# A change to a kernel

A Trainium2 kernel in raw Bass. Each change is traced through the code before it is run; then its result is given, and at the end why.

## The inputs

The reference program's inputs, by name, type and shape:

~~~text
x: float32 [3125, 128]
src: int32 [53125]
dst: int32 [53125]
edge_type_16: int32 [53125]
edge_type_32: int32 [53125]
L0_gnn_self_weight: float32 [128, 128]
L0_gnn_bases: float32 [2, 128, 128]
L0_gnn_base_weights: float32 [16, 2]
L1_gnn_basis: float32 [2, 4, 128, 128]
L1_gnn_comp: float32 [2, 32, 4]
L1_gnn_loop_w: float32 [2, 128, 128]
L1_gnn_bias: float32 [2, 128]
L2_gnn_W: float32 [128, 128]
L2_gnn_b: float32 [128]
L3_gnn_Wq: float32 [128, 128]
L3_gnn_bq: float32 [128]
L3_gnn_Wk: float32 [128, 128]
L3_gnn_bk: float32 [128]
L3_gnn_Wv: float32 [128, 128]
L3_gnn_bv: float32 [128]
~~~

## The kernel

This version passes the check below. Parts that the changes do not touch are left out, as marked.

~~~python
import math
from collections import namedtuple
from contextlib import ExitStack
import concourse.bass as bass
from concourse import mybir
F32 = mybir.dt.float32
BF16 = mybir.dt.bfloat16
F16 = mybir.dt.float16
I32 = mybir.dt.int32
ALU = mybir.AluOpType
ACT = mybir.ActivationFunctionType
AX_X = mybir.AxisListType.X
P = 128
N = 3125
E = 53125
D = 128
NT = 25
NP = NT * P
EC = 416
EP = EC * P
R16, R32 = 16, 32
NCO = 10
HEADS, HD = 8, 16
GR = 2
NG = EC // GR
W = 24
BMAX = NP + 8
AGW = BMAX + W
GRING = 40
GP = GRING // GR
SRING = 4
PB = 3
CSTEP = 8
NSTEP = EC // CSTEP
LEAD = 12
LOADS = 32
HALF = NG // 2
RING = 512
SLAB = RING + W
HI_CUT = (0, 13, NT)
KEYS = NT * W
OHS = 4
PAIRS = (NT + 1) // 2
ZLAG = 12
DB = 512
DBLK = math.ceil(NP / DB)
AB = 3
QS = 3
# ... lines 49 to 54 stand in the diff
TPARTS = math.ceil(KB / TK)
QC = 4
NQ = EC // QC
WA = 40
QR = 3
NSW = 164
KRING = 64
KQ = KRING // QC
QRING = 8
OH1 = 5
VRING = 3
OR = 3
AGA = BMAX + WA
T_ROW = KB * (P + 1)
T_FUT = T_ROW + KB * 2 * (CB + 1)
T_TAB = T_FUT + HEADS * (KB + 1)
T_W = T_TAB + NSW * 4
def ready(t, size):
    share = min(1.0, P * (t + 1) / N)
    return min(EP // size, math.ceil((share * E + 5 * math.sqrt(E * share * (1 - share))) / size) + 1)
READY = [ready(t, GR * P) for t in range(NT)]
TILE_AT = {r: t for t, r in enumerate(READY)}
READY4 = [ready(t, QC * P) for t in range(NT)]
POST_AT = [math.ceil(r / 4) + 1 for r in READY4]
PAIR_READY = [READY[min(2 * p + 1, NT - 1)] for p in range(PAIRS)]
def room(b):
# ... lines 81 to 87 stand in the diff
    DENSE_AT.setdefault(slot, []).append((n, t, j))
    DENSE_NO[t, j] = n
PAD_DST = 4095
LOW = -1.0e30
EPS = 1e-5
C_ID = 0
C_I = C_ID + P
C_REL = C_I + NSW
C_EPS = C_REL + 1
C_ONE = C_EPS + 1
C_SL = C_ONE + P
C_SF = C_SL + P
C_LIM = C_SF + P
C_LIM4 = C_LIM + NG
C_ROOM = C_LIM4 + NQ
C_W = C_ROOM + NG
def constants():
    import numpy as np
    c = np.zeros((P, C_W), np.float32)
    r = np.arange(P)
    c[:, C_ID:C_ID + P] = np.eye(P)
    c[:, C_I:C_I + NSW] = np.arange(NSW)
    k = r % 64
    c[:, C_REL] = np.where(k < R16, k, np.where(k < R16 + R32, k - R16, -1))
    c[:, C_EPS] = EPS
    c[:, C_ONE:C_ONE + P] = 1.0
    same_head = (r[:, None] % HEADS) == (r[None, :] % HEADS)
    c[:, C_SL:C_SL + P] = same_head & (r[:, None] // HEADS == CB - 1)
    c[:, C_SF:C_SF + P] = -1.0 * (same_head & (r[:, None] // HEADS == 0))
    c[:, C_ROOM:C_ROOM + NG] = [room(b) for b in range(NG)]
    for t in range(NT):
        if READY[t] < NG:
            c[:, C_LIM + READY[t]] = P * (t + 1)
        if READY4[t] < NQ:
            c[:, C_LIM4 + READY4[t]] = P * (t + 1)
    return c
def pickers():
    import numpy as np
    c = np.zeros((NSTEP, NSTEP // 4, P), np.float32)
    for j in range(NSTEP // 4):
        c[4 * j, j, 0:R16] = 1
        c[4 * j + 1, j, 64:64 + R16] = 1
        c[4 * j + 2, j, R16:R16 + R32] = 1
        c[4 * j + 3, j, 64 + R16:64 + R16 + R32] = 1
    return c.reshape(NSTEP, -1)
def bc(ap, axis, n):
    ap = ap.unsqueeze(axis)
    return ap.broadcast_to([*ap.shape[:axis], n, *ap.shape[axis + 1:]])
Engines = namedtuple("Engines", "sync gpsimd tensor scalar vector")
def program(nc, a, out):
    ctx = ExitStack()
    def sb(name, shape, dt=F32):
        return ctx.enter_context(nc.sbuf_tensor(name, shape, dt))
    def dram(name, shape, dt=F32):
        return nc.dram_tensor(name, shape, dt).ap()
    with ctx:
        d = {
            "h": dram("h_d", [4 * NP, D]),
            "A": dram("A_d", [NT, P, NP], BF16),
            "q": dram("q_d", [NP + WA, QR * D], BF16),
            "kv": dram("kv_d", [NP, 2 * D]),
        }
        con = sb("con", [P, C_W])
# ... lines 151 to 154 left out
        XH = sb("XH", [P, 2 * NT, D])
        XA = XH[:, 0:NT]
# ... lines 157 to 159 left out
        s_arr = [ctx.enter_context(nc.semaphore(f"s_arr{k}")) for k in range(GP)]
        with ExitStack() as mid:
            sums = sum_layers(nc, mid, a, d, con, dst_s, base4, n_f, ns_i, XH, idx, shared, cont, s_arr)
        att, wiped = attention(nc, ctx, out, d, con, dst_s, base4, ns_i, XH, idx, shared, cont, s_arr)
        with nc.Block() as block:
# ... lines 165 to 177 left out
            def _(act):
                sums.scalar(act, wiped)
# ... lines 180 to 194 left out
def sum_layers(nc, ctx, a, d, con, dst_s, base4, n_f, ns_i, XH, idx, shared, cont, s_arr):
    def sb(name, shape, dt=F32):
        return ctx.enter_context(nc.sbuf_tensor(name, shape, dt))
    def psum(name, shape):
        return ctx.enter_context(nc.psum_tensor(name, shape, F32))
    def sem(name):
        return ctx.enter_context(nc.semaphore(name))
    ident = con[:, C_ID:C_ID + P]
    ones_row = con[0:1, C_ONE:C_ONE + P]
    iota = con[:, C_I:C_I + W]
    agg = sb("agg", [P, 4, AGW])
    G = sb("G", [P, GRING, D])
# ... lines 207 to 229 left out
    S = sb("S", [P, SRING * GR, 4 * W])
# ... lines 231 to 233 left out
    q_s = sb("q_s", [P, QS, QR, D], BF16)
    q_r = sb("q_r", [P, 2, 2, D])
    q_z = sb("q_z", [WA, QR * D], BF16)
# ... lines 237 to 240 left out
    w_lin = sb("w_lin", [P, D])
# ... lines 242 to 251 left out
    XA, H = XH[:, 0:NT], XH[:, NT:2 * NT]
# ... lines 253 to 259 left out
    A_s = work[:, 0:AB * NP // 2].bitcast(BF16).rearrange("p (b n) -> p b n", b=AB)
    aggT = work[:, AB * NP // 2:AB * NP // 2 + NP]
    w_3 = 3 * QG * D
    q_f = work[:, 0:w_3].rearrange("p (g t d) -> p g t d", g=3, d=D)
    q_p = work[:, w_3:w_3 + NT * QR * D // 2].bitcast(BF16).rearrange("p (t s d) -> p t s d", t=NT, d=D)
    b_lin, b_kv = b_all[:, 0:D], b_all[:, 2 * D:4 * D]
# ... lines 266 to 275 left out
    later, back, width = (q_s[:, k].rearrange("p s d -> p (s d)").bitcast(F32)[:, 0:NSW] for k in range(3))
# ... lines 277 to 292 left out
    p_g = psum("p_g", [P, PB, 512])
# ... lines 294 to 297 left out
    X_C = P
    s_idx, s_dst, s_typ, s_con, s_ww, s_b = (sem(f"s_{k}") for k in ("idx", "dst", "typ", "con", "ww", "b"))
    s_runs, s_iota, s_fl, s_part, s_tb = (sem(f"s_{k}") for k in ("runs", "iota", "fl", "part", "tb"))
# ... lines 301 to 311 left out
    s_y0, s_y, s_bs, s_ba, s_std, s_rs, s_done = (sem(f"s_{k}") for k in ("y0", "y", "bs", "ba", "std", "rs", "done"))
    s_hot, s_bmm, s_bad, s_fold, s_spill, s_zero = (sem(f"s_{k}") for k in ("hot", "bmm", "bad", "fold", "spill", "zero"))
    s_ast = [sem(f"s_ast{k}") for k in range(2)]
    s_A = [sem(f"s_A{k}") for k in range(AB)]
    s_dm, s_da = sem("s_dm"), sem("s_da")
    s_step, s_tab, s_wide, s_pen, s_wipe, s_row = (
# ... lines 318 to 320 left out
    s_q = [sem(f"s_q{k}") for k in range(6)]
# ... lines 322 to 329 left out
    L = [
        Layer(0, a["x"], idx, "res", 2, 0, [w_bases[:, b, :] for b in range(2)], w_self[:], None, XA, XA, END),
        Layer(1, d["h"][0:NP, :], idx, "tanh", 4, 2, [w_basis[:, 0, b, :] for b in range(4)], w_loop[:, 0, :],
# ... lines 333 to 336 left out
    def tile_at(i):
        return TILE_AT.get(i)
# ... lines 339 to 348 left out
    def pair_place(p):
        first = 2 * P * p
        width = min(2 * P, NP - first)
        return slice(first % RING, first % RING + width), slice(first, first + width)
# ... lines 353 to 367 left out
    def sync(sp):
# ... lines 369 to 371 left out
        sp.dma_start(last_b, a["last"].partition_broadcast(P)).then_inc(s_dst, 16)
# ... lines 373 to 386 left out
        def store_pair(l, p):
            here, there = pair_place(p)
            sp.wait_ge(s_bad, pair_adds(l, p))
            if (n := sum(q % 2 == 1 and q < p for q in pairs_of(l))) > 0:
                sp.wait_ge(s_fold, n)
            sp.dma_start(d["A"][:, :, there].rearrange("s p n -> p s n"), slab[:, :, here]).then_inc(s_ast[p % 2], 16)
        def load_counts(t):
            if t >= AB:
                sp.wait_ge(s_dm, DENSE_NO[t - AB, DBLK - 1] + 1)
            sp.dma_start(A_s[:, t % AB, :], d["A"][t]).then_inc(s_A[t % AB], 16)
        def rows_of(region):
            return region.rearrange("(t p) d -> p t d", p=P)
        def sums_body(l):
            region = d["h"][l.n * NP:(l.n + 1) * NP, :]
            if l.n == 0:
                sp.dma_start(XA[:], rows_of(a["x"])).then_inc(s_xin, 16)
            work_at = sorted([(READY[t] + 10, 0, t) for t in range(NT)] + [(pair_slot(l, p), 1, p) for p in pairs_of(l)])
            for _, kind, k in work_at:
                if kind == 0:
                    store_rows(l, k, region)
                else:
                    store_pair(l, k)
                if l.n == 1 and kind == 0 and k in (8, 14):
                    spare = 2 if k == 8 else 3
                    sp.dma_start(d["h"][spare * NP:(spare + 1) * NP, :], a["x"]).then_inc(s_fill, 16)
            sp.wait_ge(s_st, 16 * NT)
            if l.n == 1:
                sp.wait_ge(s_fill, 32)
            for k in range(2):
                if (n := sum(p % 2 == k for p in pairs_of(l))) > 0:
                    sp.wait_ge(s_ast[k], 16 * n)
        def last_body():
            l = L[2]
            for t in range(AB):
                load_counts(t)
            sp.wait_ge(s_it, 7)
            res_at = sp.value_load(offs_i[0:1, 0:1], min_val=0, max_val=2 * NP)
            out_at = sp.value_load(offs_i[0:1, 1:2], min_val=2 * NP, max_val=3 * NP)
            before = d["h"][bass.ds(res_at, NP), :]
            for t in range(NT):
                sp.dma_start(XA[:, t, :], before[t * P:(t + 1) * P, :]).then_inc(s_xin, 16)
            region = d["h"][bass.ds(out_at, NP), :]
            for t in range(NT):
# ... lines 430 to 435 stand in the diff
                n = min(2, NT - 2 * u)
                rows = d["kv"][2 * u * P:(2 * u + n) * P, :].rearrange("(t p) e -> p t e", p=P)
                sp.wait_ge(s_kv, u + 1)
                sp.dma_start(rows, kv_s[:, u % 3, 0:n, :]).then_inc(s_kvst[u % 3], 16)
            for t in range(NT):
                sp.wait_ge(s_q[5], t // QG + 1)
                sp.dma_start(d["q"][t * P:(t + 1) * P, :], q_p[:, t].rearrange("p s d -> p (s d)")).then_inc(s_qst, 16)
            sp.wait_ge(s_qst, 16 * NT)
        passes(sp, npass, turn, lambda: sums_body(L[0]))
        sp.wait_ge(s_qz, 1)
        sp.dma_start(d["q"][NP:, :], q_z[:]).then_inc(s_qzd, 16)
        sp.wait_ge(s_qzd, 16)
        passes(sp, npass, turn, lambda: sums_body(L[1]))
        passes(sp, iterations(sp), turn, last_body)
        post_body()
        pass_end(sp, turn)
    def gpsimd(pool):
        turn = pool.alloc_register("turn_pool")
        pool.reg_mov(turn, 0)
        count = pool.alloc_register("npass_pool")
        pool.reg_mov(count, 1)
        pool.wait_ge(s_idx, 16)
        def body(l):
            if l.n == 2:
                pool.wait_ge(s_it, 4)
            for c in range(EC):
                g = c // GR
                if g >= GP and c % (4 * GR) == 0:
                    pool.wait_ge(s_mm, g - GP + 4)
                pool.indirect_dma_start(G[:, c % GRING, :], None, l.table,
                                        bass.IndirectOffsetOnAxis(ap=l.places[:, c:c + 1], axis=0)
                                        ).then_inc(s_arr[g % GP], 16)
        def post_body():
            pool.dma_start(runs_flat, a["runs"]).then_inc(s_dT, 16)
            pool.dma_start(ends[:, 0], a["clast"].partition_broadcast(1)).then_inc(s_rows, 16)
            pool.dma_start(ends[:, 1], a["cfirst"].partition_broadcast(1)).then_inc(s_rows, 16)
            pool.dma_start(bends, a["bends"].partition_broadcast(P)).then_inc(s_rows, 16)
            pool.wait_ge(s_dT, 16)
            for n in range(TPARTS):
                ks = slice(n * TK, min((n + 1) * TK, KB))
                pool.tensor_copy(steps[:, ks], runs[:, ks]).then_inc(s_step, 1)
                pool.wait_ge(s_step, n + 1)
                pool.tensor_tensor(jumps[:, ks], steps[:, ks, 1:P + 2], steps[:, ks, 0:P + 1], ALU.subtract).then_inc(s_tab, 1)
# ... lines 479 to 487 left out
        for k in range(3):
            pool.wait_ge(s_kvst[k], 16 * len(range(k, DUOS, 3)))
# ... lines 490 to 492 left out
    def tensor(pe):
# ... lines 494 to 504 left out
        def coef_sum(s, turned):
# ... lines 506 to 510 left out
            for j in range(4):
                for k in range(3):
                    last = pe.matmul(p_xt[:, X_C + j * 2 * NCO:X_C + (j + 1) * 2 * NCO],
                                     oht[:, s % 2, j * P:(j + 1) * P], wsplit[:, k, :], start=(k == 0), stop=(k == 2))
            last.then_inc(s_cmm, 1)
        def sums(l, g, landed):
# ... lines 517 to 521 left out
            for k in range(GR):
                c = g * GR + k
                last = pe.matmul(p_g[:, g % PB, 0:width], G[:, c % GRING, :], S[:, c % (SRING * GR), 0:width],
                                 start=(k == 0), stop=(k == GR - 1))
            last.then_inc(s_mm, 1)
        def counts(b, half):
# ... lines 528 to 531 left out
            for k in range(GR):
                slot = (b * GR + k) % OHS
                last = pe.matmul(p_d[:, 1 + half, 0:(hi - lo) * W], lows[:, slot, :], keys[:, slot, lo * W:hi * W],
                                 start=(k == 0), stop=(k == GR - 1))
            last.then_inc(s_bmm, 1)
# ... lines 537 to 544 left out
        def product(l, t):
            pe.wait_ge(s_added, READY[t])
            pe.wait_ge(s_xtc, t + 1)
            if t > 0:
                pe.wait_ge({"res": s_y, "tanh": s_done, "tanh_res": s_tanh}[l.kind], t)
            rows = slice(t * P, (t + 1) * P)
            for b in range(l.nb):
                pe.matmul(p_o[:, 0:D], agg[:, b, rows], l.weights[b], start=(b == 0), stop=False)
            last = pe.matmul(p_o[:, 0:D], xt_s[:, t % 2, :], l.self_term, start=False, stop=(l.bias is None))
            if l.bias is not None:
                last = pe.matmul(p_o[:, 0:D], ones_row, l.bias, start=False, stop=True)
            last.then_inc(s_o, 1)
        def dense(n, t, j):
            cols = slice(j * DB, min((j + 1) * DB, NP))
            width = cols.stop - cols.start
            if j == 0:
                pe.wait_ge(s_q[4], t + 1)
                pe.wait_ge(s_A[t % AB], 16 * (t // AB + 1))
            if n >= 3:
                pe.wait_ge(s_da, n - 2)
            for k in range(QR):
                last = pe.matmul(p_d[:, n % 3, 0:width], q_s[:, t % QS, k, :], A_s[:, t % AB, cols], start=(k == 0),
                                 stop=(k == QR - 1))
            last.then_inc(s_dm, 1)
        def sums_body(l):
            here = pe.snap(turn, min_val=0, max_val=1000)
            landed = [here * (16 * GR * len(range(k, NG, GP))) for k in (0, GP - 1)]
            if l.n == 2:
                pe.wait_ge(s_it, 19)
            coefs = turned = 0
            for i in range(-LEAD, l.end):
                if l.n == 0:
                    if (s := step_at(i + 12)) is not None:
                        coef_pick(s)
                    if (s := step_at(i + 8)) is not None:
                        coef_sum(s, turned)
                        coefs = s + 1
                if 0 <= i < NG:
                    sums(l, i, landed)
                if l.n < 2 and 0 <= i - 2 < NG:
                    counts((i - 2) // 2, i % 2)
                if (t := tile_at(i + 2)) is not None:
                    transposed(l, t, coefs)
                    turned = t + 1
                if (t := tile_at(i - 2)) is not None:
                    product(l, t)
# ... lines 591 to 602 stand in the diff
            pe.wait_ge(s_done, u + 1)
            if u >= 1:
                pe.wait_ge(s_xtc, u)
            for j in range(min(2, NT - 2 * u)):
                last = pe.transpose(p_xt[:, j * D:(j + 1) * D], XA[:, 2 * u + j, :], ident)
            last.then_inc(s_xtr, 1)
        def table_rows(n):
            ks = slice(n * TK, min((n + 1) * TK, KB))
            pe.wait_ge(s_tab, n + 1)
            if n > 0:
                pe.wait_ge(s_pen, n)
            pe.matmul(p_o[:, 0:(ks.stop - ks.start) * (P + 1)], spread[:].rearrange("p c h -> p (c h)"),
                      jumps[:, ks].rearrange("p k e -> p (k e)"), start=True, stop=True).then_inc(s_wide, 1)
        def keys_values(u):
            pe.wait_ge(s_xtc, u + 1)
            if u >= 3:
                pe.wait_ge(s_kv, u - 2)
            for j in range(min(2, NT - 2 * u)):
                last = pe.matmul(p_d[:, u % 3, j * 2 * D:(j + 1) * 2 * D], H[:, 2 * u + j, :], w_qkv[:, D:3 * D],
                                 start=True, stop=True)
            last.then_inc(s_pkv, 1)
        def queries(g):
            if g < 3:
                pe.wait_ge(s_kv, DUOS - 2 + g)
            else:
                pe.wait_ge(s_q[0], g - 2)
            for j in range(min(QG, NT - g * QG)):
                last = pe.matmul(p_d[:, (DUOS + g) % 3, j * D:(j + 1) * D], H[:, g * QG + j, :], w_qkv[:, 0:D],
# ... lines 631 to 640 stand in the diff
                    last_transposed(u)
                if 0 <= u - 3 < TPARTS:
                    table_rows(u - 3)
            for g in range(QGROUPS):
                queries(g)
        passes(pe, npass, turn, lambda: sums_body(L[0]))
        passes(pe, npass, turn, lambda: sums_body(L[1]))
        passes(pe, iterations(pe), turn, lambda: sums_body(L[2]))
        post_body()
        pass_end(pe, turn)
    def scalar(act, wiped):
        act.dma_start(con[:], a["con"]).then_inc(s_con, 16)
        for w, name in ((w_self, "w_self"), (w_bases, "w_bases"), (w_basis, "w_basis"), (w_loop, "w_loop"),
                        (w_lin, "w_lin"), (w_qkv, "w_qkv"), (b_rows, "b_rows")):
            act.dma_start(w[:], a[name]).then_inc(s_ww, 16)
        act.dma_start(b_all[:], a["b_rows"][0, 2 * D:6 * D].partition_broadcast(P)).then_inc(s_ball, 16)
        turn = act.alloc_register("turn_act")
        act.reg_mov(turn, 0)
        act.wait_ge(s_con, 16)
        npass = loops(act)
        def coef_out(s):
            act.wait_ge(s_cmm, s + 1)
            act.activation(coef[:, s * CSTEP:(s + 1) * CSTEP, :].rearrange("p c f -> p (c f)"),
                           p_xt[:, X_C:X_C + CSTEP * NCO], ACT.Copy).then_inc(s_cf, 1)
        def copy_transposed(t, used):
            act.wait_ge(s_xtr, t + 1)
            if t >= 2:
                act.wait_ge(used, t - 1)
            act.activation(xt_s[:, t % 2, :], p_xt[:, 0:D], ACT.Copy).then_inc(s_xtc, 1)
        def tanh(l, t):
            act.wait_ge(s_o, t + 1)
            if l.kind == "tanh":
                act.activation(l.x_out[:, t, :], p_o[:, 0:D], ACT.Tanh).then_inc(s_done, 1)
            else:
                if t >= 2:
                    act.wait_ge(s_y, t - 1)
                act.activation(act_o[:, t % 2, :], p_o[:, 0:D], ACT.Tanh)
                act.activation(act_r[:, t % 2, :], p_o[:, 0:D], ACT.Relu, scale=Z).then_inc(s_tanh, 1)
        def deviation(t):
            act.wait_ge(s_ba, t + 1)
            if t >= 2:
                act.wait_ge(s_rs, t - 1)
            act.activation(std[:, t % 2, :], mv[:, t % 2, 1:2], ACT.Sqrt, bias=con[:, C_EPS:C_EPS + 1],
                           scale=1.0).then_inc(s_std, 1)
        def deviations(u):
            n = min(2, NT - 2 * u)
            two = slice(u % 2 * 2, u % 2 * 2 + n)
            act.wait_ge(s_ba, u + 1)
            if u >= 2:
                act.wait_ge(s_rs, u - 1)
            act.activation(std[:, two, 0], mv[:, two, 1], ACT.Sqrt, bias=con[:, C_EPS:C_EPS + 1], scale=1.0).then_inc(s_std, 1)
        def last_copy(u):
            n = min(2, NT - 2 * u)
            act.wait_ge(s_xtr, u + 1)
# ... lines 695 to 704 stand in the diff
            act.wait_ge(s_wide, n + 1)
            act.activation(pen[:, ks], p_o[:, 0:(ks.stop - ks.start) * (P + 1)].rearrange("p (k e) -> p k e", e=P + 1),
                           ACT.Copy, scale=LOW).then_inc(s_pen, 1)
        def part(g, k):
            tiles = slice(g * QG, min((g + 1) * QG, NT))
            act.wait_ge(s_q[2 * k], g + 1)
            act.activation(q_p[:, tiles, k, :], q_f[:, g % 3, 0:tiles.stop - tiles.start, :],
                           ACT.Copy).then_inc(s_q[2 * k + 1], 1)
        def sums_body(l):
            if l.n == 2:
                act.wait_ge(s_it, 9)
                act.activation(agg[:].rearrange("p b n -> p (b n)"), agg[:].rearrange("p b n -> p (b n)"), ACT.Copy,
                               scale=KEEP).then_inc(s_keep, 1)
            for i in range(-LEAD, l.end):
                if l.n == 0 and (s := step_at(i + 7)) is not None:
                    coef_out(s)
                if (t := tile_at(i + 1)) is not None:
                    copy_transposed(t, s_o)
                if l.kind != "res" and (t := tile_at(i - 3)) is not None:
                    tanh(l, t)
                if l.kind != "tanh" and (t := tile_at(i - 4)) is not None:
                    deviation(t)
        def post_body():
            for u in range(DUOS):
                deviations(u)
                last_copy(u)
                wipe(u)
                if 0 <= u - 3 < TPARTS:
                    chunk_tables(u - 3)
            for i in range(QGROUPS + 2):
                for k in range(3):
                    if 0 <= i - k < QGROUPS:
                        part(i - k, k)
        passes(act, npass, turn, lambda: sums_body(L[0]))
        act.wait_ge(s_ball, 16)
        act.activation(b_q, b_q, ACT.Copy, scale=float(HD) ** -0.5).then_inc(s_bq, 1)
        act.activation(agg[:].rearrange("p b n -> p (b n)"), bc(con[:, C_ONE:C_ONE + 1], 2, 4 * AGW)[:, 0], ACT.Copy,
                       scale=0.0).then_inc(s_clr, 1)
        passes(act, npass, turn, lambda: sums_body(L[1]))
        passes(act, iterations(act), turn, lambda: sums_body(L[2]))
        post_body()
        pass_end(act, turn)
    def vector(dve):
# ... lines 748 to 750 left out
        dve.tensor_tensor(rel_0[:].rearrange("p (g k) -> p g k", k=GR), dst_s[:].rearrange("p (g k) -> p g k", k=GR),
                          bc(base_b[:], 2, GR), ALU.subtract).then_inc(s_prep, 1)
# ... lines 753 to 756 left out
        dve.tensor_tensor(late_r, base_b[:], con[:, C_LIM:C_LIM + NG], ALU.is_lt).then_inc(s_np, 1)
# ... lines 758 to 773 left out
        dve.tensor_copy(spread[:], bc(con[0:CB, C_ID:C_ID + CB], 2, HEADS))
# ... lines 775 to 785 left out
        dve.tensor_tensor(full_r, base_b[:], con[:, C_ROOM:C_ROOM + NG], ALU.is_gt).then_inc(s_fl, 1)
# ... lines 787 to 811 left out
        n_w, sweeps = n_f[:, 2:3], con[:, C_I:C_I + NSW]
# ... lines 813 to 815 left out
        dve.tensor_tensor(late4[:], base4[:], con[:, C_LIM4:C_LIM4 + NQ], ALU.is_lt).then_inc(s_n4, 1)
# ... lines 817 to 835 left out
        dve.scalar_tensor_tensor(tab[:, :, 1], later, float(NP), width, ALU.mult, ALU.max)
# ... lines 837 to 844 left out
        def coef_eq(s):
# ... lines 846 to 848 left out
            dve.tensor_scalar(oht[:, s % 2, :], p_a[:], con[:, C_REL:C_REL + 1], None,
                              ALU.is_equal).then_inc(s_eq, 1)
        def factors(l, g):
# ... lines 852 to 857 left out
            for k in range(GR):
                c = c0 + k
                last = dve.scalar_tensor_tensor(S[:, slot + k, 0:l.nb * W].rearrange("p (b w) -> p b w", w=W),
                                                bc(iota, 1, l.nb), rel[:, c:c + 1],
                                                bc(coef[:, c, l.f0:l.f0 + l.nb], 2, W), ALU.is_equal, ALU.mult)
            last.then_inc(s_S, 1)
        def add(l, g):
# ... lines 865 to 876 left out
            dve.tensor_tensor(place, place, p_g[:, g % PB, 0:l.nb * W].rearrange("p (b w) -> p b w", w=W),
# ... lines 878 to 913 left out
        def residual(l, t):
            if t == 0:
                dve.wait_ge(s_xin, 16 if l.n == 0 else 16 * NT)
            if l.kind == "tanh_res":
                dve.wait_ge(s_tanh, t + 1)
                dve.scalar_tensor_tensor(y[:, t % 2, :], act_o[:, t % 2, :], M1, XA[:, t, :], ALU.mult,
                                         ALU.add).then_inc(s_y0, 1)
                dve.wait_ge(s_y0, t + 1)
# ... lines 922 to 940 left out
        def split(t, step, values, n, after):
            r, row = q_r[:, t % 2], q_s[:, t % QS]
            if step == 0:
                dve.wait_ge(after, n)
                dve.tensor_copy(row[:, 0, :], values).then_inc(s_q[0], 1)
                return
            dve.wait_ge(s_q[step - 1], t + 1)
# ... lines 948 to 955 left out
            ins.then_inc(s_q[step], 1)
        def dense_add(n, t, j):
            cols = slice(j * DB, min((j + 1) * DB, NP))
            width = cols.stop - cols.start
            dve.wait_ge(s_dm, n + 1)
            if t == 0:
                dve.tensor_copy(aggT[:, cols], p_d[:, n % 3, 0:width]).then_inc(s_da, 1)
                return
            dve.wait_ge(s_da, DENSE_NO[t - 1, j] + 1)
            dve.tensor_tensor(aggT[:, cols], aggT[:, cols], p_d[:, n % 3, 0:width], ALU.add).then_inc(s_da, 1)
        def iteration_start():
# ... lines 967 to 969 left out
            dve.tensor_scalar(GOF, Z, float(NP), float(NP), ALU.mult, ALU.add).then_inc(s_it, 1)
# ... lines 971 to 973 left out
            dve.tensor_scalar(offs_i[:, 0:1], Z[0:1], 2.0 * NP, None, ALU.mult).then_inc(s_it, 1)
            dve.tensor_scalar(offs_i[:, 1:2], Z[0:1], float(NP), 2.0 * NP, ALU.mult, ALU.add).then_inc(s_it, 1)
# ... lines 976 to 984 left out
            dve.tensor_scalar(wz[:], w_lin[:], Z, None, ALU.mult).then_inc(s_it, 1)
# ... lines 986 to 993 left out
        def sums_body(l):
            for i in range(-LEAD, l.end):
# ... lines 996 to 1002 left out
                    if 0 <= i < NG:
                        one_hots(l, i)
                    if 0 <= i - 4 < NG:
                        count_add(l, (i - 4) // 2, i % 2)
                    pair_events(l, i)
                if l.kind != "tanh":
                    if (t := tile_at(i - 5)) is not None:
                        inverse(t)
                        normalise(t)
                    if (t := tile_at(i - 4)) is not None:
                        residual(l, t)
                        statistics(t)
                        moments(t)
                if l.n == 2:
                    for n, t, j in DENSE_AT.get(i - 1, []):
                        dense_add(n, t, j)
                    for step in range(5):
                        if (t := tile_at(i - SPLIT_LAG[step])) is not None:
                            if step == 0 and t >= QS:
                                dve.wait_ge(s_dm, DENSE_NO[t - QS, DBLK - 1] + 1)
                            split(t, step, XA[:, t, :], t + 1, s_done)
                if l.n < 2 and i == NG + 2:
                    dve.tensor_scalar(rel[:], rel[:], -float(W), None, ALU.add).then_inc(s_it, 1)
                    dve.tensor_scalar(base_w[:], base_w[:], float(W), float(BMAX), ALU.add,
                                      ALU.min).then_inc(s_it, 1)
        def row_tables(n):
            if n == 0:
                dve.memset(shared[0:1, T_ROW:T_TAB], LOW)
                dve.wait_ge(s_rows, 48)
                ins = dve.tensor_tensor(cont[:], bends[:, 0], bends[:, 1], ALU.is_equal)
            elif n == 1:
                ins = dve.tensor_tensor(eq_r[:, 0], ends[:, 0, 0:EC], ends[:, 0, 1:EC + 1], ALU.is_equal)
            elif n == 2:
                ins = dve.tensor_tensor(eq_r[:, 1], ends[:, 1, 0:EC], ends[:, 1, 1:EC + 1], ALU.is_equal)
            elif n == 3:
                ins = dve.tensor_tensor(eq_f, ends[:, 1, 0:EC:CB], ends[:, 1, CB:EC + 1:CB], ALU.is_equal)
            elif n == 4:
                dve.wait_ge(s_row, 4)
                ins = dve.tensor_scalar(pen_r[:, :, 0, 1:CB + 1], eq_r[:, 0].rearrange("p (k c) -> p k c", c=CB), -1.0,
                                        -LOW, ALU.add, ALU.mult)
            elif n == 5:
                ins = dve.tensor_scalar(pen_r[:, :, 1, 0:CB], eq_r[:, 1].rearrange("p (k c) -> p k c", c=CB), -1.0,
                                        -LOW, ALU.add, ALU.mult)
# ... lines 1046 to 1051 stand in the diff
            tiles = slice(2 * u, 2 * u + n)
# ... lines 1053 to 1059 stand in the diff
            dve.wait_ge(s_y, u + 1)
            for j in range(n):
                last = dve.bn_stats(bn6[:, two.start + j, :], y[:, two.start + j, :])
            last.then_inc(s_bs, 1)
            dve.wait_ge(s_bs, u + 1)
            for j in range(n):
                last = dve.bn_aggr(mv[:, two.start + j, :], bn6[:, two.start + j, :])
            last.then_inc(s_ba, 1)
        def last_back(u, aside):
            n = min(2, NT - 2 * u)
            two = slice(u % 2 * 2, u % 2 * 2 + n)
            dve.wait_ge(s_std, u + 1)
            dve.reciprocal(rstd[:, two, :], std[:, two, :]).then_inc(s_rs, 1)
            dve.wait_ge(s_rs, u + 1)
            for j in range(n):
                t, k = 2 * u + j, two.start + j
                last = dve.tensor_scalar(XH[:, t:t + NT + 1, :][:, bass.ds(aside, 1), :].rearrange("p a d -> p (a d)"),
                                         y[:, k, :], mv[:, k, 0:1], rstd[:, k, :], ALU.subtract, ALU.mult)
            last.then_inc(s_done, 1)
        def keys_values(u):
            n = min(2, NT - 2 * u)
            dve.wait_ge(s_pkv, u + 1)
            if u >= 3:
                dve.wait_ge(s_kvst[u % 3], 16 * (u // 3))
            dve.tensor_tensor(kv_s[:, u % 3, 0:n, :], p_d[:, u % 3, 0:n * 2 * D].rearrange("p (t d) -> p t d", t=n),
                              bc(b_kv, 1, n), ALU.add).then_inc(s_kv, 1)
        def scaled(g):
            n = min(QG, NT - g * QG)
            dve.wait_ge(s_pq, g + 1)
            if g >= 3:
                dve.wait_ge(s_q[5], g - 2)
            dve.scalar_tensor_tensor(q_f[:, g % 3, 0:n, :], p_d[:, (DUOS + g) % 3, 0:n * D].rearrange("p (t d) -> p t d", d=D),
                                     float(HD) ** -0.5, bc(b_q, 1, n), ALU.mult, ALU.add).then_inc(s_q[0], 1)
        def rest(g, k):
            n = min(QG, NT - g * QG)
            dve.wait_ge(s_q[2 * k - 1], g + 1)
            part = q_f[:, g % 3, 0:n, :]
# ... lines 1097 to 1105 stand in the diff
                    last_back(u, aside)
                if 1 <= u < 8:
                    row_tables(u - 1)
            dve.wait_ge(s_bq, 1)
            for i in range(QGROUPS + 2):
                if i < QGROUPS:
                    scaled(i)
                for k in (1, 2):
                    if 0 <= i - k < QGROUPS:
                        rest(i - k, k)
        def pass_close():
            dve.reg_add(turn, turn, 1)
            dve.wait_ge(s_end, dve.snap(turn, min_val=1, max_val=1000) * 4)
            dve.nop(nofuse=True)
            dve.sem_clear(per_pass)
            dve.sem_inc(s_go, 1)
        for l in L[0:2]:
            dve.tensor_copy(rel[:], rel_0[:]).then_inc(s_lay, 1)
            dve.tensor_copy(base_w[:], base_b[0:1, :]).then_inc(s_lay, 1)
            dve.wait_ge(s_lay, 2 + 2 * l.n)
            with dve.Fori(0, npass):
                sums_body(l)
                dve.wait_ge(s_it, 2)
                dve.wait_ge(s_bad, 2 * HALF)
                pass_close()
        with dve.Fori(0, iterations(dve)):
# ... lines 1132 to 1137 stand in the diff
        post_body()
        pass_close()
        return gathered
    return Engines(sync, gpsimd, tensor, scalar, vector)
def attention(nc, ctx, out, d, con, dst_s, base4, ns_i, XH, idx, shared, cont, s_arr):
    def sb(name, shape, dt=F32):
        return ctx.enter_context(nc.sbuf_tensor(name, shape, dt))
    def psum(name, shape):
        return ctx.enter_context(nc.psum_tensor(name, shape, F32))
    def sem(name):
        return ctx.enter_context(nc.semaphore(name))
    ident = con[:, C_ID:C_ID + P]
    iota = con[:, C_I:C_I + WA]
    one = con[0:1, C_ONE:C_ONE + 1]
    pen, pen_r, pen_f, tab = tables(shared)
    G = sb("G2", [P, KRING, 2 * D])
    agg = sb("agg2", [P, 2, AGA])
    SC = sb("SC", [P, EC, HEADS])
    cur = sb("cur", [P, 4])
    q_off = sb("q_off", [1, NQ], I32)
    base_w = sb("base_w2", [1, NQ], I32)
    rel = sb("rel2", [P, EC])
    idb = sb("idb", [P, P], BF16)
    oh1 = sb("oh1", [P, OH1, CB, WA])
    ohn = sb("ohn", [P, 2, CB, QR * WA], BF16)
    oht = sb("oht2", [QR * WA, QRING, QC * P], BF16)
    QW = sb("QW", [QR * WA, QRING, D], BF16)
    x3, prod = XH[:, 0:NT], XH[:, NT:NT + CB]
    hs = sb("hs", [P, CB, HEADS])
    FB = sb("FB", [P, 2, P])
    R0 = sb("R0", [1, 2, HEADS, CB + 1])
    R1 = sb("R1", [1, 2, HEADS, CB + 1])
    R2 = sb("R2", [1, 2, P])
    pen_b = sb("pen_b", [1, 2, 2, HEADS, CB + 1])
    RB = sb("RB", [1, HEADS, KB + 1])
    fut = sb("fut", [1, 2, HEADS, KB + 1])
    ic = sb("ic", [P, 2])
    M = sb("M", [P, 2, P])
    Dt = sb("Dt", [P, P])
    pT = sb("pT", [P, P])
    ps = sb("ps", [P, 2, CB, HEADS])
    al = sb("al", [P, 2])
    PV = sb("PV", [P, VRING, QC, D])
# ... lines 1181 to 1199 left out
    s_fb, s_rows, s_r0, s_pen, s_scan, s_carry, s_r2, s_cols, s_ic, s_fb2, s_m, s_d = (
        sem(f"a_{k}") for k in ("fb", "rows", "r0", "pen", "scan", "carry", "r2", "cols", "ic", "fb2", "m", "d"))
# ... lines 1202 to 1229 left out
    def sync(sp):
# ... lines 1231 to 1234 left out
        def window(q):
            if q % QRING == 0:
                sp.load(regs, q_off[0:1, q:q + QRING])
            off = sp.snap(regs[q % QRING], min_val=0, max_val=NP)
            if q >= QRING:
                sp.wait_ge(s_qe, q - QRING + 1)
            sp.dma_start(QW[:, q % QRING, :], d["q"][bass.ds(off, WA), :].rearrange("n (s d) -> (n s) d", s=QR)).then_inc(s_qw[q % QRING], 16)
# ... lines 1242 to 1268 left out
    def tensor(pe):
# ... lines 1270 to 1276 left out
        def one_hot_rows(q):
# ... lines 1278 to 1281 left out
            for c in range(QC):
                last = pe.matmul(p_oh[0:QR * WA, c * P:(c + 1) * P], ohn[:, k % 2, j * QC + c, :], idb[:],
                                 start=True, stop=True)
            last.then_inc(s_oh, 1)
        def queries(q):
# ... lines 1287 to 1290 left out
            for c in range(QC):
                last = pe.matmul(p_qe[:, q % 2, c * D:(c + 1) * D], oht[:, q % QRING, c * P:(c + 1) * P],
                                 QW[:, q % QRING, :], start=True, stop=True)
            last.then_inc(s_qe, 1)
# ... lines 1295 to 1305 left out
        def difference(k):
            pe.wait_ge(s_m, k + 1)
            pe.matmul(p_sm[:, X_DIF:X_DIF + 1], con[:, C_SL:C_SL + P], M[:, (k - 1) % 2, P - 1:P], start=True,
                      stop=False)
            pe.matmul(p_sm[:, X_DIF:X_DIF + 1], con[:, C_SF:C_SF + P], M[:, k % 2, 0:1], start=False,
# ... lines 1311 to 1317 left out
        def window_sums(q):
# ... lines 1319 to 1326 left out
            for c in range(QC):
                last = pe.matmul(p_w[0:HEADS, q % 2, WA:2 * WA], ps[:, k % 2, j * QC + c, :],
                                 oh1[:, k % OH1, j * QC + c, :], start=(c == 0), stop=(c == QC - 1))
            last.then_inc(s_mm, 1)
# ... lines 1331 to 1334 left out
        def output_t(t):
            nodes = slice(t * P, (t + 1) * P)
# ... lines 1337 to 1344 left out
            pe.matmul(p_po(t)[:, X_OUT + P:X_OUT + P + HEADS], agg[0:HEADS, 1, nodes], con[0:HEADS, C_ID:C_ID + HEADS],
# ... lines 1346 to 1385 left out
    def scalar(act):
# ... lines 1387 to 1391 left out
        def thrice(q):
# ... lines 1393 to 1396 left out
            chunks = slice(j * QC, (j + 1) * QC)
            act.activation(ohn[:, k % 2, chunks].rearrange("p c (w s) -> p c w s", s=QR),
                           bc(oh1[:, k % OH1, chunks], 3, QR), ACT.Copy).then_inc(s_ohn, 1)
        def one_hot_copy(q):
# ... lines 1401 to 1403 left out
            act.activation(oht[:, q % QRING, :], p_oh[0:QR * WA, :], ACT.Copy).then_inc(s_ohc, 1)
        def rows_copy(k):
            act.wait_ge(s_rows, k + 1)
            act.activation(R0[0:1, 0, :, 1:CB + 1], p_sm[0:1, 0:P].rearrange("p (c h) -> p h c", h=HEADS), ACT.Copy)
            act.activation(R0[0:1, 1, :, 0:CB], p_sm[0:1, P:2 * P].rearrange("p (c h) -> p h c", h=HEADS),
                           ACT.Copy).then_inc(s_r0, 1)
        def penalties(k):
            if k >= 2:
                act.wait_ge(s_scan, k - 1)
            act.activation(pen_b[0:1, k % 2], bc(pen_r[0:1, k], 2, HEADS), ACT.Copy).then_inc(s_pen, 1)
        def rows_ordered(k):
            act.wait_ge(s_scan, k + 1)
            act.activation(R2[0:1, 0].rearrange("p (c h) -> p h c", h=HEADS), R1[0:1, 0, :, 0:CB], ACT.Copy)
            act.activation(R2[0:1, 1].rearrange("p (c h) -> p h c", h=HEADS), R1[0:1, 1, :, 1:CB + 1],
                           ACT.Copy).then_inc(s_r2, 1)
        def columns_copy(k):
            act.wait_ge(s_cols, k + 1)
            act.activation(ic[:], p_sm[:, X_COL:X_COL + 2], ACT.Copy).then_inc(s_ic, 1)
# ... lines 1422 to 1424 left out
        def weights_copy(k):
# ... lines 1426 to 1428 left out
            act.activation(ps[:, k % 2].rearrange("p c h -> p (c h)"), p_bk[:, 0:P], ACT.Copy).then_inc(s_ps, 1)
# ... lines 1430 to 1432 left out
        def deviation(t):
# ... lines 1434 to 1436 left out
            act.activation(std[:, t % 2, :], mv[:, t % 2, 1:2], ACT.Sqrt, bias=con[:, C_EPS:C_EPS + 1],
                           scale=1.0).then_inc(s_std, 1)
        def body():
            act.wait_ge(s_lay, 1)
            act.activation(agg[:], agg[:], ACT.Copy, scale=cur[:, 2:3]).then_inc(s_keep, 1)
# ... lines 1442 to 1469 left out
    def vector(dve, turn_sums):
# ... lines 1471 to 1478 left out
        def sweep_start():
# ... lines 1480 to 1482 left out
            dve.tensor_scalar(q_off[:], base4[0:1, :], cur[0:1, 1:2], float(NP), ALU.add, ALU.min).then_inc(s_lay, 1)
            dve.tensor_scalar(base_w[:], base4[0:1, :], cur[0:1, 0:1], float(BMAX), ALU.add,
                              ALU.min).then_inc(s_lay, 1)
            dve.scalar_tensor_tensor(rel[:].rearrange("p (q c) -> p q c", c=QC),
                                     dst_s[:].rearrange("p (q c) -> p q c", c=QC), cur[:, 0:1],
                                     bc(base4[:], 2, QC), ALU.subtract, ALU.subtract).then_inc(s_lay, 1)
# ... lines 1489 to 1496 left out
        def one_hots(k):
# ... lines 1498 to 1500 left out
            for j in range(4):
                c = k * CB + j * QC
                dve.tensor_tensor(oh1[:, k % OH1, j * QC:(j + 1) * QC, :], bc(iota, 1, QC),
                                  bc(rel[:, c:c + QC], 2, WA), ALU.is_equal).then_inc(s_oh1, 1)
# ... lines 1505 to 1528 left out
        def row_max(k):
# ... lines 1530 to 1538 left out
            last = dve.tensor_copy(RB[0:1, :, k], R1[0:1, 1, :, 0])
            if k + 1 < KB:
                dve.tensor_copy(R0[0:1, 0, :, 0], R1[0:1, 0, :, CB])
                last = dve.tensor_copy(R0[0:1, 1, :, CB], fut[0:1, 1, :, k + 2])
            last.then_inc(s_carry, 1)
# ... lines 1544 to 1554 left out
        def values(q):
# ... lines 1556 to 1559 left out
            dve.tensor_tensor(PV[:, q % VRING].rearrange("p c (d h) -> p c d h", h=HEADS),
                              G[:, slot:slot + QC, D:2 * D].rearrange("p c (d h) -> p c d h", h=HEADS),
                              bc(p_bk[:, j * QC * HEADS:(j + 1) * QC * HEADS].rearrange("p (c h) -> p c h", h=HEADS), 2, HD), ALU.mult).then_inc(s_pv, 1)
# ... lines 1563 to 1586 left out
        def outputs(t):
# ... lines 1588 to 1593 left out
            dve.tensor_tensor(heads(ot[:, t % 2, :]), heads(p_po(t)[:, X_OUT:X_OUT + P]), bc(zr[:, t % 2, :], 1, HD),
# ... lines 1595 to 1609 left out
        before = dve.snap(turn_sums, min_val=1, max_val=1000)
# ... lines 1611 to 1665 left out
    wiped = (agg[:].rearrange("p b n -> p (b n)"), SC[:].rearrange("p c h -> p (c h)"))
    return Engines(sync, gpsimd, tensor, scalar, vector), wiped
def layout(i):
# ... lines 1669 to 1682 left out
    return {
        "x": np.concatenate([f(i["x"]), np.zeros((NP - N, D), np.float32)]),
# ... lines 1685 to 1687 left out
        "last": f(ends[:, -1]),
# ... lines 1689 to 1699 left out
        "con": constants(),
# ... lines 1701 to 1704 left out
        "w_lin": f(f(i["L2_gnn_W"]).T),
# ... lines 1706 to 1709 left out
def kernel(**inputs):
# ... lines 1711 to 1716 left out
    aps = {k[3:]: nc.dram_tensor(k, v.shape, _mybir.dt.from_np(v.dtype), kind="ExternalInput").ap()
# ... lines 1718 to 1722 left out
~~~

## The check

Each version is built for the chip and then run in the instruction-level simulator with its race detector on. The run must end, and the outputs must be finite and agree with the reference within bounds. A version can fail by a data race, a semaphore race, a deadlock, NaN or inf, wrong values, a read of memory that it has not written, or a refusal by the build. The simulator fills memory that was never written with NaN and refuses most reads of bytes that still belong to an earlier tile.

## Change 1, to the kernel above

~~~diff
--- before.py
+++ after.py
@@ -49,6 +49,7 @@
 QG = 4
 QGROUPS = math.ceil(NT / QG)
 DUOS = math.ceil(NT / 2)
+LATE_WIPES = DUOS - 2
 KB = 26
 CB = EC // KB
 TK = 3
@@ -81,7 +82,8 @@
     done = sum((r + ZLAG // 2 <= b) or (b >= HALF and r <= HALF) for r in PAIR_READY[:PAIRS - 2])
     return P * 2 * (2 + done) - W
 SPLIT_LAG = (5, 6, 6, 7, 7)
-DENSE = sorted((READY[t] + 9 + j, t, j) for t in range(NT) for j in range(DBLK))
+TAIL = (NT - 2, NT - 1)
+DENSE = sorted((READY[t] + 9 + j, t, j) for t in range(TAIL[0]) for j in range(DBLK))
 DENSE_AT = {}
 DENSE_NO = {}
 for n, (slot, t, j) in enumerate(DENSE):
@@ -430,6 +432,8 @@
                 store_rows(l, t, region)
                 if t + AB < NT:
                     load_counts(t + AB)
+            for t in TAIL:
+                sp.wait_ge(s_A[t % AB], 16 * (t // AB + 1))
             sp.wait_ge(s_st, 16 * NT)
         def post_body():
             for u in range(DUOS):
@@ -591,12 +595,22 @@
                 if l.n == 2:
                     for n, t, j in DENSE_AT.get(i, []):
                         dense(n, t, j)
+        def dense_tail(j):
+            cols = slice(j * DB, min((j + 1) * DB, NP))
+            if j > 0:
+                pe.wait_ge(s_da, j)
+            for t in TAIL:
+                for k in range(QR):
+                    last = pe.matmul(p_g[:, 2, 0:cols.stop - cols.start], q_s[:, t % QS, k, :], A_s[:, t % AB, cols],
+                                     start=(t == TAIL[0] and k == 0), stop=(t == TAIL[1] and k == QR - 1))
+            last.then_inc(s_dm, 1)
         def last_product(u):
-            if u >= 3:
-                pe.wait_ge(s_y0, u - 2)
+            if u >= 2:
+                pe.wait_ge(s_y0, u - 1)
+            pe.wait_ge(s_da, 2 * u * P // DB + 1)
             for j in range(min(2, NT - 2 * u)):
                 t = 2 * u + j
-                last = pe.matmul(p_g[:, u % 3, j * D:(j + 1) * D], aggT[:, t * P:(t + 1) * P], w_lin[:], start=True,
+                last = pe.matmul(p_g[:, u % 2, j * D:(j + 1) * D], aggT[:, t * P:(t + 1) * P], w_lin[:], start=True,
                                  stop=True)
             last.then_inc(s_o, 1)
         def last_transposed(u):
@@ -631,10 +645,13 @@
                                  start=True, stop=True)
             last.then_inc(s_pq, 1)
         def post_body():
+            dense_tail(0)
             last_product(0)
             for u in range(DUOS + 1):
                 if u + 1 < DUOS:
                     last_product(u + 1)
+                if u % 2 == 0 and u // 2 + 1 < DBLK:
+                    dense_tail(u // 2 + 1)
                 if u >= 1:
                     keys_values(u - 1)
                 if u < DUOS:
@@ -695,10 +712,15 @@
             act.activation(H[:, 2 * u:2 * u + n, :].rearrange("p t d -> p (t d)"), p_xt[:, 0:n * D],
                            ACT.Copy).then_inc(s_xtc, 1)
         def wipe(k):
-            for ap in wiped:
-                n = ap.shape[1]
-                act.activation(ap[:, k * n // DUOS:(k + 1) * n // DUOS],
-                               bc(con[:, C_ONE:C_ONE + 1], 2, (k + 1) * n // DUOS - k * n // DUOS)[:, 0], ACT.Copy,
+            ap, n = wiped[0], wiped[0].shape[1]
+            act.activation(ap[:, k * n // DUOS:(k + 1) * n // DUOS],
+                           bc(con[:, C_ONE:C_ONE + 1], 2, (k + 1) * n // DUOS - k * n // DUOS)[:, 0], ACT.Copy,
+                           scale=0.0).then_inc(s_wipe, 1)
+            if k == LATE_WIPES:
+                act.wait_ge(s_da, DBLK)
+            if k >= LATE_WIPES:
+                ap, n, part = wiped[1], wiped[1].shape[1] // 2, k - LATE_WIPES
+                act.activation(ap[:, part * n:(part + 1) * n], bc(con[:, C_ONE:C_ONE + 1], 2, n)[:, 0], ACT.Copy,
                                scale=0.0).then_inc(s_wipe, 1)
         def chunk_tables(n):
             ks = slice(n * TK, min((n + 1) * TK, KB))
@@ -1046,6 +1068,11 @@
             else:
                 ins = dve.tensor_scalar(pen_f[:, :, 0:KB], bc(eq_f, 1, HEADS), -1.0, -LOW, ALU.add, ALU.mult)
             ins.then_inc(s_row, 1)
+        def tail_add(j):
+            cols = slice(j * DB, min((j + 1) * DB, NP))
+            dve.wait_ge(s_dm, j + 1)
+            dve.tensor_tensor(aggT[:, cols], aggT[:, cols], p_g[:, 2, 0:cols.stop - cols.start],
+                              ALU.add).then_inc(s_da, 1)
         def last_front(u):
             n = min(2, NT - 2 * u)
             two = slice(u % 2 * 2, u % 2 * 2 + n)
@@ -1053,7 +1080,7 @@
             dve.wait_ge(s_o, u + 1)
             if u >= 2:
                 dve.wait_ge(s_done, u - 1)
-            dve.tensor_tensor(y[:, two, :], p_g[:, u % 3, 0:n * D].rearrange("p (t d) -> p t d", d=D), bc(b_lin, 1, n),
+            dve.tensor_tensor(y[:, two, :], p_g[:, u % 2, 0:n * D].rearrange("p (t d) -> p t d", d=D), bc(b_lin, 1, n),
                               ALU.add).then_inc(s_y0, 1)
             dve.wait_ge(s_y0, u + 1)
             dve.scalar_tensor_tensor(y[:, two, :], y[:, two, :], 0.0, XA[:, tiles, :], ALU.max, ALU.add).then_inc(s_y, 1)
@@ -1097,9 +1124,12 @@
             dve.tensor_tensor(part, part, q_p[:, g * QG:g * QG + n, k - 1, :], ALU.subtract).then_inc(s_q[2 * k], 1)
         def post_body():
             aside = dve.value_load(np_i[0:1, 2:3], min_val=0, max_val=NT)
+            tail_add(0)
             for u in range(DUOS + 2):
                 if u < DUOS:
                     last_front(u)
+                if u % 2 == 0 and u // 2 + 1 < DBLK:
+                    tail_add(u // 2 + 1)
                 if 0 <= u - 2:
                     keys_values(u - 2)
                 if u < DUOS:
@@ -1132,6 +1162,7 @@
             iteration_start()
             sums_body(L[2])
             dve.wait_ge(s_da, len(DENSE))
+            dve.wait_ge(s_q[4], NT)
             pass_close()
         gathered = dve.alloc_register("gathered_dve")
         dve.reg_mov(gathered, turn)
~~~

### Trace

**Step 1. The hunks, in order.**
1. `LATE_WIPES = DUOS - 2`: 13 - 2 = 11.
2. `TAIL = (23, 24)`; `DENSE` covers tiles 0..22, so `len(DENSE)` is 23*7 = 161.
3. SP `last_body`: waits on `s_A` for the tail tiles.
4. PE: `dense_tail(j)` into `p_g[:, 2]`; `last_product` uses banks `u % 2`, with a moved `s_y0` wait and a new `s_da` wait.
5. PE `post_body`: places the `dense_tail` calls.
6. ACT `wipe`: `agg2` in 13 parts; `SC` in two late halves after `s_da >= 7`; `s_wipe` total changes.
7. DVE `tail_add(j)`: `p_g[:, 2]` into `aggT`, increments `s_da`.
8. `last_front` reads `p_g[:, u % 2]`.
9. DVE `post_body`: places the `tail_add` calls.
10. DVE iteration: `wait_ge(s_q[4], NT)` before `pass_close`.

**Step 2. `DENSE` numbering.** `DBLK = ceil(3200/512) = 7`. Which remaining lookups of `DENSE_NO` could ask for tile 23 or 24? `load_counts(t)` asks for `t - AB`, at most 21. `split` step 0 asks for `t - QS`, at most 21. `dense_add` asks for `t - 1`, at most 21. No KeyError. `n` runs 0..160 without gaps, so `s_da >= n - 2` and bank `n % 3` stay consistent. The DVE wait on `len(DENSE)` follows to 161.

**Step 3. Does the pass still reach the split of tile 24?** `READY[24] = 208`, so step 4 falls at i = 208 + 7 = 215. The old last dense add was at 208+9+6+1 = 224, so the old end of this pass exceeded 224. The definition of `END` is left out. No printed line derives it from `DENSE`, and i = 215 lay well inside the old range.

**Step 4. Operands of the tail products.** `dense_tail` reads `q_s` slots 23%3 = 2 and 24%3 = 0, and `A_s` slots 2 and 0. Slot 1 belongs to tile 22, and no later tile displaces the two.

For `A_s`: slot 0 receives t = 0,3,..,24, nine loads, 144; the wait is `16 * (24 // 3 + 1) = 144`. Slot 2 receives t = 2,..,23, eight loads, 128; the wait is 128. SP therefore holds the complete counts before its end of pass, which also orders the DMA increments before the clear. Partial increments of 16 are no concern, since the full total is demanded.

For `q_s`: PE no longer executes `pe.wait_ge(s_q[4], t + 1)` for 23 and 24. Is a write left unfinished when post starts? `dve.wait_ge(s_q[4], NT)` precedes `pass_close`; step 4 itself waits on `s_q[3]` at the same tile, and so on down, so all three rows have landed. PE enters post through the handshake ending in `dve.sem_inc(s_go, 1)`. The next iteration may overwrite these slots unread, harmlessly; only the last iteration feeds post.

**Step 5. Lifetime in the work area during post.** `A_s` is floats 0..4799 of `work`, slot 0 at 0..1599 and slot 2 at 3200..4799; `aggT` is 4800..7999. `q_f` covers 0..1535 and `q_p` 1536..6335, so both collide with live tail operands if early. `scaled(0)` is the first `q_f` write, after the DVE loop, and hence after `tail_add(6)` waited `s_dm >= 7`: every tail matmul is complete. `part` waits `s_q[0]`, raised by `scaled`. `aggT` is no longer read either, since `last_front(12)` waited `s_o >= 13`. Closed for these aliases. The placement of other temporaries, such as `runs`, `ends` and `kv_s`, is in left-out lines, so that cannot be judged.

**Step 6. `p_g` banks.** Each `[P, 512]` fp32 slice is one 2 KiB bank. Bank 2: `dense_tail(j)` waits `s_da >= j`, so `tail_add(j-1)` has finished reading before PE overwrites. `tail_add(j)` waits `s_dm >= j + 1`, on the increment of the last of six matmuls. The Trainium skill says in the PSUM page that `first_mm` clears the whole bank's bits and later matmuls accumulate; the only `start=True` is tile 23, k = 0, so six terms sum. The last block is 128 columns, 3072..3199.

Banks 0 and 1: `last_product(2)` rewrites bank 0 after `s_y0 >= 1`, meaning `last_front(0)` has read it; `last_product(12)` waits 11, meaning `last_front(10)`. The general wait u - 1 matches two buffers. Reads and writes of different banks may overlap under that page's collision rule. Closed by the waits.

**Step 7. `aggT` dependences.** `last_product(u)` reads columns 256u..256u+255, block u // 2, and waits `2*u*128 // 512 + 1`: u = 0 gives 1, u = 1 gives 1, u = 2 gives 2, u = 11 gives 6, u = 12 gives 7. Each is exactly the needed add. An add to block j+1 runs beside a read of block j or earlier, on disjoint columns. The base sums were complete through `wait_ge(s_da, 161)`. `s_da` and `s_dm` must restart at zero in post; they already needed that between iterations, as `s_da >= len(DENSE)` and `DENSE_NO` count within one pass.

**Step 8. Deadlock walk.** PE: tail 0, product 0 (`s_da` 1), product 1 (`s_da` 1), tail 1 (`s_da` 1), transpose 0 (`s_done` 1). DVE: add 0, front 0, add 1, back 0. Add 1 needs tail 1, which stands before the transpose that needs back 0. No cycle.

At u = 1 PE runs product 2 (`s_y0` 1, `s_da` 2, both given at DVE u = 0). At u = 2: product 3 (`s_y0` 2, `s_da` 2), then tail 2; DVE runs front 2, add 2, then `keys_values(0)`, whose PE part ran at u = 1. In the middle, u = 6: product 7 needs `s_da` 4 from add 3 at DVE u = 4; tail 4 needs 4. At u = 10: product 11 needs 6, tail 6 needs 6 (add 5, DVE u = 8); DVE add 6. At u = 11: product 12 needs 7. All are met by earlier trips.

**Step 9. The wipes.** `n = 416*8 // 2 = 1664`, `k` = 11 and 12 give parts 0 and 1, covering 3328 exactly. `bc` yields `[P, 1664]`. The name `part` is local to `wipe`, so the function `part` survives. ACT at u = 11 waits `s_da >= 7`, given at DVE u = 10; nothing DVE does up to there needs ACT u = 11's wipe. The total of `s_wipe` falls from 26 to 15. Does a wait expect 26? No printed line waits on `s_wipe`, and the left-out lines cannot be checked.

Does the early `agg2` wipe hit live `q_s`? `G2` is 65536 B, so relative to the common base, if both stacks allocate in order, `agg2` is 65536..91519 and `SC` 91520..104831. `agg` plus `G` end at 72192; the tensors allocated after them, two copies of `rel` (3328 B) among them, push `q_s` further up. That is consistent with `q_s` lying past `agg2`, under or beyond `SC`, which is wiped only after the tail products. The exact order is left out.

**Step 10. Legality.** The tail matmuls use bf16 operands with fp32 PSUM output, at most 512 columns, as `dense` does. `tail_add` has one PSUM and one SBUF input, legal for VectorE.

**Step 11. Weighing.** Every printed dependence closes. The riskiest new access is the post-pass read of `q_s` and `A_s`, closed by `dve.wait_ge(s_q[4], NT)`, the SP `s_A` waits and the wipe's `act.wait_ge(s_da, DBLK)`. What remains is unseen: overlap of `agg2` or post temporaries with the tail operands (a race), and an unseen `s_wipe` count (a hang). The forecast is a pass.

Verdict before the run: it passes the check (chance of passing: 80 in 100).

### Result

The version passed the check.

## Why change 1 passed

A near version read memory that it had not written, or went out of bounds:

~~~text
RuntimeError: Attempt to read data for sbuf tensor q_s (id: 44) accessed memory that's potentially conflicting with
  - SC (line 1177, 
~~~

From that version to this one:

~~~diff
--- before.py
+++ after.py
@@ -51,5 +51,4 @@
 DUOS = math.ceil(NT / 2)
 LATE_WIPES = DUOS - 2
-SC_PARTS = {**{k: [k] for k in range(8)}, 8: [12], LATE_WIPES: [8, 9], LATE_WIPES + 1: [10, 11]}
 KB = 26
 CB = EC // KB
@@ -720,8 +719,7 @@
             if k == LATE_WIPES:
                 act.wait_ge(s_da, DBLK)
-            for part in SC_PARTS.get(k, []):
-                ap, n = wiped[1], wiped[1].shape[1]
-                act.activation(ap[:, part * n // DUOS:(part + 1) * n // DUOS],
-                               bc(con[:, C_ONE:C_ONE + 1], 2, (part + 1) * n // DUOS - part * n // DUOS)[:, 0], ACT.Copy,
+            if k >= LATE_WIPES:
+                ap, n, part = wiped[1], wiped[1].shape[1] // 2, k - LATE_WIPES
+                act.activation(ap[:, part * n:(part + 1) * n], bc(con[:, C_ONE:C_ONE + 1], 2, n)[:, 0], ACT.Copy,
                                scale=0.0).then_inc(s_wipe, 1)
         def chunk_tables(n):
~~~

The tail tiles' dense products now run after the pass, so `q_s` and `A_s` are read during post, when ACT is already clearing the attention buffers. `SC` is allocated after the `mid` stack closes, so it can take the bytes of `q_s`. The message confirms that they overlap. The code's rule is that a wipe of shared bytes must follow their last read.

`dense_tail(0)` to `dense_tail(6)` all read `q_s`. In this version `SC` is cleared only at k = 11 and 12, after `act.wait_ge(s_da, DBLK)`. `s_da` reaches 7 only after `tail_add(6)`, which waits `s_dm >= 7`, so every tail matmul has finished. `last_product(12)` also waits `s_da >= 7` before the twelfth transpose, which `last_copy(11)` awaits, so the lateness itself already gives this order.

The near version cleared parts 0 to 7 at k = 0 to 7 and part 12 at k = 8, with no such order. At k = 0 only tails 0 and 1 are known to be done; at k = 8 tail 6 still lies ahead. Its message, a read of `q_s` conflicting with `SC`, likely comes from a later `dense_tail` matmul meeting one of those early parts. Which part is not shown.

The remaining hazards close too: `p_g` bank 2 through `s_da` and `s_dm`, `q_f` through `tail_add(6)`.

On a chip. No chip run of this version is shown, and a pass in the simulator leaves that open.

The trace in hindsight. Step 9 decided the case: it put `q_s` possibly under `SC`, "which is wiped only after the tail products", and the near message confirms that overlap. Its byte positions rested on a guessed allocation order. Step 3 on `END` and step 7 on fresh post counts used left-out lines. The recount holds: 161 dense blocks, `s_A` totals 144 and 128, slot 215 for the last split, halves of 1664, and an `s_wipe` total of 15 against 26. The pass settles, for the simulator, the doubts over a hidden `s_wipe` count and over `agg2` or post temporaries lying on live tail operands.

To carry over. When products move past a phase boundary, find every later clear of buffers that may reuse their operands' bytes, and check that each clear follows the last such read through a semaphore, as `s_da` does here.
